# A change to a kernel

A Trainium2 kernel in raw Bass. Each change is traced through the code before it is run; then its result is given, and at the end why.

## The inputs

From the reference program:

~~~python
kernel_name = 'mk_gnn_preln_d4_gnn_r8_1c03f0'
~~~

The reference program's inputs, by name, type and shape:

~~~text
x: float32 [12500, 64]
src: int32 [200000]
dst: int32 [200000]
edge_attr_32: float32 [200000, 32]
edge_type_16: int32 [200000]
L0_gnn_weight: float32 [16, 64, 64]
L0_gnn_h_bias: float32 [64]
L0_gnn_loop_weight: float32 [64, 64]
L1_gnn_W: float32 [64, 128]
L1_gnn_b: float32 [64]
L2_gnn_W1: float32 [160, 128]
L2_gnn_b1: float32 [128]
L2_gnn_W2: float32 [128, 64]
L2_gnn_b2: float32 [64]
L2_gnn_Wn: float32 [64, 64]
L2_gnn_bn: float32 [64]
L3_gnn_u: float32 [256, 64]
L3_gnn_W1: float32 [96, 128]
L3_gnn_b1: float32 [128]
L3_gnn_W2: float32 [192, 64]
L3_gnn_b2: float32 [64]
~~~

## The kernel

This version passes the check below. Parts that the changes do not touch are left out, as marked.

~~~python
from contextlib import ExitStack
import concourse.bass as bass
from concourse import mybir
F32 = mybir.dt.float32
BF16 = mybir.dt.bfloat16
I32 = mybir.dt.int32
ALU = mybir.AluOpType
ACT = mybir.ActivationFunctionType
AX = mybir.AxisListType
DVE_ENGINE = mybir.EngineType.DVE
SP_ENGINE = mybir.EngineType.SP
ACT_ENGINE = mybir.EngineType.Activation
PE_ENGINE = mybir.EngineType.PE
P = 128
D = 64
FE = 32
H = 128
# ... lines 18 to 20 left out
E = 200000
KW = 7
BLK = P * KW
NB = -(-N // BLK)
# ... lines 25 to 27 left out
TILES = 4
GE = P * TILES
PER = 8
SLOTS = 4
ITERS = -(-E // (GE * PER))
G = ITERS * PER
# ... lines 34 to 48 left out
PIECES, PIECE = 4, 25
# ... lines 50 to 56 left out
def make_panels():
    panels, first, at = [], 0, 0
# ... lines 59 to 64 left out
PANELS, TABLE = make_panels()
LATE = 3
SEQUENCE = list(range(LATE, len(PANELS))) + list(range(LATE))
# ... lines 68 to 75 left out
def gnn_program(nc, x, src, dst, edge_attr, edge_type, w_rel, b_rel, w_loop, w_sum, b_sum,
# ... lines 77 to 85 left out
    with ExitStack() as ctx:
        def sb(name, shape, dt=F32, scope=ctx):
            return scope.enter_context(nc.sbuf_tensor(name, shape, dt))
        held = []
        def sem(name):
            held.append(nc.alloc_semaphore(name=name))
            return held[-1]
# ... lines 93 to 114 left out
        ident = sb("ident", [P, P])
# ... lines 116 to 130 left out
        with ExitStack() as early:
# ... lines 132 to 134 left out
            first_nodes(nc, sem, xs, w0_parts, rel_table, ident)
# ... lines 136 to 141 left out
        for layer in range(4):
            layer_phase(nc, sem, layer, env)
# ... lines 144 to 147 left out
def setup(nc, sem, env):
    x, src, dst, edge_type = env["x"], env["src"], env["dst"], env["edge_type"]
    xs, ident, iota, ident_bf = env["xs"], env["ident"], env["iota"], env["ident_bf"]
# ... lines 151 to 157 left out
    loaded = sem("setup_loaded")
# ... lines 159 to 170 left out
    with ExitStack() as scope:
        def sb(name, shape, dt=F32):
            return scope.enter_context(nc.sbuf_tensor(name, shape, dt))
# ... lines 174 to 230 left out
        with nc.Block() as block:
# ... lines 232 to 255 left out
            def _(sp):
# ... lines 257 to 275 left out
                bias = lambda b: b.rearrange("(a f) -> a f", a=1)
# ... lines 277 to 298 left out
                for to, of in loads:
                    sp.dma_start(to, of).then_inc(loaded, 16)
                sp.wait_ge(loaded, 16 * len(loads))
                sp.sem_inc(everything, 1)
            @block.vector
            def _(dve):
# ... lines 305 to 356 left out
                dve.sem_inc(low_ready, 1)
# ... lines 358 to 397 left out
                dve.sem_inc(bad_ready, 1)
# ... lines 399 to 409 left out
                dve.sem_inc(keys_ready, 1)
# ... lines 411 to 444 left out
            def _(pe):
                pe.wait_ge(chain, 1)
                for n, (to, laid, c) in enumerate(lists):
# ... lines 448 to 463 left out
                    for u in range(TILES):
# ... lines 465 to 469 left out
                        elif to is low_key or to is frame_key:
                            r = rows_of(c)
                            last = nc.tensor.transpose(turn[:, 0:r], laid[0:r, c, u * P:(u + 1) * P],
                                                       ident[0:r, 0:r])
                        else:
                            view = laid[:, c, :].rearrange("g (p u) -> g u p", u=TILES)
                            last = nc.tensor.transpose(turn, view[:, u, :], ident[:, :])
                    last.then_inc(turned, 1)
                for c in range(CH):
                    last = nc.tensor.matmul(row_ps[0:NB, c * P:(c + 1) * P], base_wide[:, c, :], ident[:, :],
# ... lines 480 to 482 left out
                for half in range(2):
                    nc.tensor.transpose(w_ps[0:D, half * D:(half + 1) * D],
                                        w_sum_raw[:, half * D:(half + 1) * D],
                                        ident[0:D, 0:D]).then_inc(turned, 1)
                pe.wait_ge(ready_made, 1)
                nc.tensor.matmul(sum_ps[0:1, 64:64 + NB], ready[:, :], ident[0:NB, 0:NB], start=True,
                                 stop=True).then_inc(turned, 1)
            @block.scalar
            def _(act):
                act.wait_ge(edges_loaded, 9 * 16)
                nc.scalar.copy(src_f[:, :, :], raw_src[:, :, :]).then_inc(lists_ready, 1)
                nc.scalar.copy(row_f[:, :, :], raw_typ[:, :, :]).then_inc(lists_ready, 1)
                act.wait_ge(low_ready, 1)
                nc.scalar.copy(low_f[:, :, :], low_i[:, :, :]).then_inc(low_ready, 1)
                for n, (to, _, c) in enumerate(lists):
                    act.wait_ge(turned, n + 1)
                    turned_lists = turn_ps[n % 4][:, :].rearrange("p (u g) -> p u g", u=TILES)
                    if to is low_key or to is frame_key:
                        groups = rows_of(c)
                        nc.scalar.activation(
                            to[:, c * GE:c * GE + groups * TILES].rearrange("p (g u) -> p u g", u=TILES),
                            turned_lists[:, :, 0:groups], ACT.Copy,
                            bias=-1.0 if to is frame_key else 0.0).then_inc(evacuated, 1)
                        continue
                    if to is frame_base:
                        groups = rows_of(c)
                        split = min(max(DOUBLE_1 - c * P, 0), groups)
                        at = c * GE - min(DOUBLE_1, c * P) * TILES // 2
                        parts = [(at, 0, split, 2), (at + split * TILES // 2, split, groups, 1)]
                        parts = [part for part in parts if part[1] < part[2]]
                        for at, g0, g1, tiles in parts:
                            held = TILES // tiles
                            last = nc.scalar.copy(
                                to[:, at:at + (g1 - g0) * held].rearrange("p (g v) -> p v g", v=held),
# ... lines 517 to 519 left out
                    groups = min(P, G - c * P)
                    if c == 0:
                        nc.scalar.activation(
                            to[:, G * TILES:(G + PER) * TILES].rearrange("p (g u) -> p u g", u=TILES),
                            turned_lists[:, :, 0:PER], ACT.Copy,
                            bias=float(-P) if to is rel_dst else 0.0)
                    nc.scalar.copy(
                        to[:, c * GE:c * GE + groups * TILES].rearrange("p (g u) -> p u g", u=TILES),
                        turned_lists[:, :, 0:groups]).then_inc(evacuated, 1)
# ... lines 529 to 541 left out
def first_nodes(nc, sem, xs, w0_parts, table, ident):
# ... lines 543 to 559 left out
    with ExitStack() as scope:
        def sb(n, shape, dt=F32):
            return scope.enter_context(nc.sbuf_tensor("first_" + n, shape, dt))
# ... lines 563 to 576 left out
        with nc.Block() as block:
            @block.tensor
            def _(pe):
                pe.sem_inc(turned, 2)
                pe.sem_inc(own_ready, 1)
                pe.sem_inc(rows_ready, 2 * KW)
                def turn(b, s):
                    pe.wait_ge(h_ready, b + 1)
                    pe.wait_ge(low_ready, b + 1)
                    pe.sem_inc(turn_begun, 1)
                    for k in range(KW):
                        last = nc.tensor.transpose(ht_ps[0:D, k * P:(k + 1) * P], h[s][:, k, :], ident[:, :])
# ... lines 589 to 619 left out
            def _(act):
                act.sem_inc(rows_copied, 2)
# ... lines 622 to 624 left out
                def first_part(b, s):
                    act.wait_ge(rows_ready, (b + 1) * KW)
                    act.wait_ge(turned, b + 3)
                    nc.scalar.copy(ht_ab[s][0:D, :], ht_ps[0:D, 0:BLK]).then_inc(high_ready, 1)
                def copy_rows(b, s, more):
                    for k in range(KW):
# ... lines 631 to 637 left out
                        nc.scalar.copy(rows[k][:, :], row_ps[slot][:, :]).then_inc(rows_copied, 1)
# ... lines 639 to 646 left out
            def _(pool):
                with pool.Fori(0, PAIRS) as q:
                    for s in range(2):
# ... lines 650 to 652 left out
                        pool.sem_inc(copy_begun, 1)
                        nc.gpsimd.tensor_copy(ht_ac[s][0:D, :], ht_ab[s][0:D, :]).then_inc(high_copied, 1)
            @block.vector
            def _(dve):
                dve.sem_inc(own_added, 1)
                dve.sem_inc(low_ready, 1)
                def linker(at):
                    done = [0]
                    def link(ins):
                        done[0] += 1
                        ins.then_inc(step, 1)
                        dve.wait_ge(step, at + done[0])
                    return link
                def normalise(b, s, at):
                    xb = xs[:, bass.ds(b, 1), :].rearrange("p a (k f) -> p (a k) f", k=KW)
                    link = linker(at)
                    norm_steps(nc, link, xb, mean[:, :], rstd[:, :], xc, sq)
                    dve.sem_inc(var_ready, 1)
# ... lines 671 to 673 left out
                    link(nc.vector.scalar_tensor_tensor(
                        out=h[s][:, :, :], in0=xc[:, :, :], scalar=0.0,
                        in1=rstd[:, :].unsqueeze(2).to_broadcast([P, KW, D]), op0=ALU.max, op1=ALU.mult))
                    dve.sem_inc(h_ready, 1)
                def split(b, s, at):
                    link = linker(at)
# ... lines 680 to 686 left out
                    dve.sem_inc(low_ready, 1)
                def add_own(b):
                    xb = xs[:, bass.ds(b, 1), :].rearrange("p a f -> p (a f)")
# ... lines 690 to 705 left out
            def _(sp):
                to = table.rearrange("(b k p r) f -> b k p (r f)", p=P, k=KW, r=RELS)
                for k in range(KW):
                    sp.sem_inc(stored[k], 16)
                with sp.Fori(0, NB) as b:
                    for k in range(KW):
                        sp.wait_ge(rows_copied, b * KW + k + 3)
                        sp.dma_start(to[bass.ds(b, 1), k].rearrange("a p f -> (a p) f"),
# ... lines 714 to 716 left out
def norm_steps(nc, link, xb, mean, var, xc, sq):
    link(nc.vector.tensor_reduce(mean, xb, AX.X, ALU.add))
    link(nc.vector.tensor_scalar(mean, mean, 1.0 / D, None, ALU.mult))
    link(nc.vector.tensor_tensor(xc[:, :, :], xb, mean.unsqueeze(2).to_broadcast([P, KW, D]), ALU.subtract))
# ... lines 721 to 723 left out
def layer_phase(nc, sem, layer, env):
    name = f"layer{layer}_"
    mlp = layer == 2
    final = layer == 3
    dense = layer in (1, 3)
    build = layer == 0
    nxt = layer + 1
    paired = nxt in (1, 3)
    acc = env["acc"]
    table, next_table = env["tables"][layer], env["tables"][nxt]
    pair_table, next_pair = env["pair_tables"][layer], env["pair_tables"][nxt]
    idx = env["idx_rel"] if layer == 0 else env["idx_src"]
    own_weights, sum_weights = env["own_weights"][nxt], env["sum_weights"][layer]
    wp3b, w_edge, share = env["wp3b"], env["w_edge"], env["share"]
    ident, ident_bf, iota = env["ident"], env["ident_bf"], env["iota"]
    xs, rel_dst, edge_attr, out = env["xs"], env["rel_dst"], env["edge_attr"], env["out"]
    counts, frame_base = env["counts"], env["frame_base"]
    low_key, frame_key, count_iota = env["low_key"], env["frame_key"], env["count_iota"]
    control = env["control"][0 if layer == 0 else 1]
    ordered, masked = (env["ordered"][0 if layer == 0 else 1], env["masked"][0 if layer == 0 else 1])
    width = H if mlp else D
    sums = D + FE + 1 if layer == 0 else width
    FIRST = DENSE_1 // PER if dense else 0
    NIT = ITERS - 1 - FIRST
    NG = NIT * PER
    STEPS = PIECES * len(PANELS) if dense else NG
    PARTS = 11
    PART_STEPS = (((0,), (1, 2, 3, 4), (5, 6), (7, 8), (9, 10)) if dense else
                  tuple((part,) for part in range(PARTS)))
    groups_by = [-(-NG * (z + 1) // STEPS) for z in range(STEPS)]
    first_step = {}
    for b in range(NB - 1):
        if not dense:
# ... lines 757 to 768 left out
    for m, b in enumerate(sorted(first_step, key=lambda b: (first_step[b], b))):
        begin = max(first_step[b], free)
        free = begin + len(PART_STEPS)
        for n, parts in enumerate(PART_STEPS):
            parts_at[begin + n] = (parts, b, m)
# ... lines 774 to 778 left out
    gathered = [sem(name + f"gathered{g}") for g in range(PER)]
    sel_ready = sem(name + "sel_ready")
    summed = sem(name + "summed")
    acc_added = sem(name + "acc_added")
    cleared = sem(name + "cleared")
    shifted = sem(name + "shifted")
# ... lines 785 to 791 stand in the diff
        flip_ready = sem(name + "flip_ready")
        pre_ready = sem(name + "pre_ready")
        pre_added = sem(name + "pre_added")
        relu_ready = sem(name + "relu_ready")
    if build:
# ... lines 797 to 804 left out
    if dense:
# ... lines 806 to 811 left out
    SLOT_PER, SLOT, DONE = 1, 1 + PER - SLOTS, 1 + PER
# ... lines 813 to 834 left out
    with ExitStack() as scope:
        def sb(n, shape, dt=F32):
            return scope.enter_context(nc.sbuf_tensor(name + n, shape, dt))
        def ps(n, shape=(P, 512), dt=F32):
            return scope.enter_context(nc.psum_tensor(name + n, list(shape), dt))
        if mlp:
            acc = sb("hidden_acc", [P, ACC_W])
        idx_slot = [sb(f"idx{g}", [P, TILES], I32) for g in range(PER)]
# ... lines 843 to 849 stand in the diff
            sel_bf = [sb(f"sel_bf{j}", [P, TILES, P], BF16) for j in range(SLOTS)]
            sel_t = [sb(f"sel_t{i}", [P, TILES * P]) for i in range(2)]
            attr_t = [sb(f"attr_t{i}", [P, P]) for i in range(2)]
            rcv = [sb(f"rcv{j}", [P, H]) for j in range(SLOTS)]
# ... lines 854 to 860 left out
        stage_rows = {0: D, 1: DEG + 1, 2: H, 3: DEG + 1}[layer]
# ... lines 862 to 876 left out
        ht_ps = ps("ht_ps") if mlp else post_ps
# ... lines 878 to 881 left out
        steps = {0: 9, 1: 12, 2: 10, 3: 1}[layer]
        halves = [range(0, 4), range(4, KW)]
        out_blocks = out[0:(NB - 1) * BLK, :].rearrange("(b k p) f -> b p k f", p=P, k=KW)
        if build:
# ... lines 886 to 906 left out
            for q in range(NG - 4):
                while r < N_PAIRS and sum(weight[:r + 1]) * (NG - 4) <= sum(weight) * (q + 1):
# ... lines 909 to 912 left out
        if dense:
# ... lines 914 to 933 left out
        def load_bases(engine_type, p, group, count=PER, highest=N - 1):
            _, values = nc.values_load_multi_w_load_instructions(
                env["base_row"][0:1, bass.ds(group, count)], engines=[engine_type], min_val=0, max_val=N - 1)
            return [nc.s_assert_within(v + p * P, min_val=0, max_val=highest,
                                       skip_runtime_bounds_check_because="the table is zero where p is not")
                    for v in values]
        def load_ordered(engine_type, group):
            _, values = nc.values_load_multi_w_load_instructions(
                env["ordered_row"][0:1, bass.ds(group, PER)], engines=[engine_type], min_val=0, max_val=NPAD,
                skip_runtime_bounds_check_because="the table holds nodes, or the spare columns behind them")
            return values
        def run(eng, engine_type, edges, nodes, each_pass=None):
# ... lines 946 to 950 left out
            with eng.Fori(0, n_passes) as p:
                with eng.Fori(0, last_block) as b:
                    _, (lo, hi) = nc.values_load_multi_w_load_instructions(
                        schedule[0:1, bass.ds(b, 2)], engines=[engine_type], min_val=0, max_val=ITERS)
                    with eng.If(lo < hi):
                        with eng.Fori(lo, hi) as i:
                            edges(NIT + p * ITERS + i, p, nc.s_assert_within(
                                first + i, min_val=0, max_val=ITERS - 1,
                                skip_runtime_bounds_check_because="the schedule ends at ITERS"))
                    with eng.If(p == n_passes - 1):
                        nodes(nc.s_assert_within(
                            first_block + b, min_val=0, max_val=NB - 1,
                            skip_runtime_bounds_check_because="last_block is at most NB"), static_blocks + b)
                if each_pass:
                    each_pass(p)
        with nc.Block() as block:
            @block.gpsimd
            def _(pool):
                of = table[0] if mlp else table
                def gather_group(q):
                    g, group = q % PER, FIRST * PER + q
                    padding = group * GE >= E
                    pool.wait_ge(summed, q + SLOT_PER)
                    for u in range(1 if padding else TILES):
                        at = group * TILES + u
                        nc.gpsimd.indirect_dma_start(
                            msg[g][:, u, 0:2 * D if dense else width], None, of,
                            bass.IndirectOffsetOnAxis(ap=idx[:, at:at + 1], axis=0),
                        ).then_inc(gathered[g], 16 * TILES if padding else 16)
                def gather_slot(n, r, g):
                    pool.wait_ge(idx_in[g], r * 16 + 16)
                    pool.wait_ge(summed, n * PER + g + SLOT_PER)
                    pool.sem_inc(gather_begun, 1)
                    for u in range(TILES):
                        nc.gpsimd.indirect_dma_start(
                            msg[g][:, u, 0:2 * D if dense else width], None, of,
                            bass.IndirectOffsetOnAxis(ap=idx_slot[g][:, u:u + 1], axis=0),
                        ).then_inc(gathered[g], 16)
                for q in range(NG):
# ... lines 990 to 992 left out
                    with pool.Fori(0, last) as i:
                        for g in range(PER):
                            gather_slot(NIT + p * ITERS + i, p * ITERS + i, g)
            @block.sync
# ... lines 997 to 1014 stand in the diff
                        with sp.If(i < ITERS - 1):
# ... lines 1016 to 1046 stand in the diff
                                 ).then_inc(rcv_in[q % PER], 16)
                def store_frames(k):
                    g0, ng, tiles, fw, at = panel_of(k)
                    w = TILES // tiles * PIECE * fw
                    to = counts[at:at + PIECES * P * ng * w].rearrange("(s p w) -> p s w", s=PIECES, p=P)
# ... lines 1052 to 1055 left out
                def load_piece(s):
                    _, ng, tiles, fw, at = PANELS[SEQUENCE[s // PIECES]]
                    w = ng * TILES // tiles * PIECE * fw
                    of = counts[at:at + PIECES * P * w].rearrange("(s p w) -> s p w", s=PIECES, p=P)
# ... lines 1060 to 1062 left out
                if dense:
# ... lines 1064 to 1069 left out
                if build:
                    for q in range(SLOTS):
                        load_attr_group(q)
                    for q in range(NG):
                        if q + SLOTS < NG:
                            load_attr_group(q + SLOTS)
                        else:
                            load_attr(NIT, first, q + SLOTS - NG, None)
                        for k in range(pairs_before[q] // 2, pairs_before[q + 1] // 2):
                            store_frames(k)
                if dense:
                    for s in range(RING, len(PANELS) * PIECES):
                        load_piece(s)
                if mlp:
                    for q in range(NG):
# ... lines 1085 to 1088 left out
                    bases = load_bases(SP_ENGINE, 0, first * PER, SLOTS)
                    for g in range(SLOTS):
                        load_attr(NIT, first, g, bases[g])
                    sp.sem_inc(branch_begun, 1)
                last = load_last(sp)
                with sp.Fori(0, load_passes(sp)) as p:
                    with sp.Fori(0, last) as j:
                        n = NIT + p * ITERS + j
                        i = nc.s_assert_within(first + j, min_val=0, max_val=ITERS - 1,
                                               skip_runtime_bounds_check_because="first + last is ITERS")
                        bases = load_bases(SP_ENGINE, p, i * PER + SLOTS, highest=NPAD) if mlp else [None] * PER
                        following = sp.snap((i + 1) % ITERS)
# ... lines 1101 to 1107 stand in the diff
                            else:
                                load_attr(n + 1, following, g + SLOTS - PER, bases[g])
                runs = sp.value_load(control["runs"][0:1, 0:1], min_val=1, max_val=MAX_PASSES * ITERS)
                if build:
                    for j in range(STAGES):
                        sp.wait_ge(counts_stored[j], 16 * ((N_PAIRS // 2 - j + STAGES - 1) // STAGES))
                all_idx = sp.snap(runs * 16 + 16)
                all_attr = sp.snap(runs * 16 + (16 * NIT + 16))
# ... lines 1116 to 1122 stand in the diff
            def _(act):
                if mlp:
# ... lines 1125 to 1144 stand in the diff
                    nc.scalar.copy(attr_t[g % 2][:, :], attr_ps)
                    nc.scalar.copy(sel_t[g % 2][:, :], sel_ps).then_inc(flip_ready, 1)
                def widen(g):
                    j = g % SLOTS
                    nc.scalar.copy(sel[j][:, :, :], sel_bf[j][:, :, :])
                def relu(n, g):
                    act.wait_ge(pre_added, n * PER + g + DONE)
                    nc.scalar.activation(msg[g][:, :, :], msg[g][:, :, :], ACT.Relu).then_inc(relu_ready, 1)
                def evacuate(r):
# ... lines 1154 to 1160 left out
                    for z in range(units_of(r)):
# ... lines 1162 to 1164 left out
                        of = of.rearrange("p v (s w) -> p v s w", s=spread)
                        if tiles == 1:
                            part = to[:, 2 * (r % 2):2 * (r % 2) + 2, z * spread:(z + 1) * spread, :]
                        else:
                            part = to[:, r % 2, 2 * z * spread:2 * (z + 1) * spread, :].rearrange(
# ... lines 1170 to 1178 stand in the diff
                            relu(n, t)
                            widen((t + 2) % PER)
                def node_part(part, b, m):
                    if part == 0:
                        act.wait_ge(block_final, m + 1)
                        at = bass.ds(b * BLK, BLK)
                        nc.scalar.copy(stage[0:stage_rows, :], acc[0:stage_rows, at]).then_inc(staged, 1)
                    if part == 1 and final:
                        act.wait_ge(lin_ready, m + 1)
                        half = BLK // 2
                        nc.scalar.copy(lin[:, :].rearrange("p (t c) -> p t c", t=2),
# ... lines 1190 to 1196 left out
                        act.sem_inc(branch_begun, 1)
                        with act.If(b < NB - 1):
                            safe = nc.s_assert_within(b, min_val=0, max_val=NB - 2,
                                                      skip_runtime_bounds_check_because="it is tested")
                            act.dma_start(out_blocks[bass.ds(safe, 1)].rearrange("a p k f -> (a p) k f"),
                                          xs[:, bass.ds(safe, 1), :].rearrange("p a (k f) -> p (a k) f", k=KW)
# ... lines 1203 to 1208 left out
                    if part == 5 and paired:
                        act.wait_ge(h_ready, m + 1)
                        nc.scalar.activation(pair[:, :, 0, :], h[:, :, :], ACT.Copy, scale=HIGH
                                             ).then_inc(pair_high, 1)
                    if part in (6, 8):
# ... lines 1214 to 1216 left out
                        nc.scalar.copy(ht[0:D, w0:w0 + cols], ht_ps[0:D, 0:cols]).then_inc(ht_ready, 1)
                    if part == 8 and paired:
                        act.wait_ge(pair_high, m + 1)
                        act.wait_ge(pair_low, m + 1)
                        act.dma_start(next_pair[bass.ds(b, 1)].rearrange("a p c -> (a p) c"),
                                      pair[:, :, :, :].rearrange("p k t f -> p (k t f)")).then_inc(stored, 16)
                        to = next_table.rearrange("(b k p) f -> b p k f", p=P, k=KW)
                        act.dma_start(to[bass.ds(b, 1)].rearrange("a p k f -> (a p) k f"),
                                      pair[:, :, :, :].rearrange("p k t f -> p k (t f)")).then_inc(stored, 16)
                    if part == 9 and nxt == 2:
                        act.wait_ge(stored, 16 * stores * (m + 1))
                        for k in range(KW):
                            act.wait_ge(rows_ready, m * KW + k + 1)
                            nc.scalar.copy(rows[:, :, k * H:(k + 1) * H],
# ... lines 1231 to 1233 left out
                        for t in range(2):
                            to = next_table[t][0:NPAD, :].rearrange("(b k p) f -> b p k f", p=P, k=KW)
                            act.dma_start(to[bass.ds(b, 1)].rearrange("a p k f -> (a p) k f"),
                                          rows[:, t, :].rearrange("p (k f) -> p k f", k=KW)
                                          ).then_inc(stored, 16)
                def node_parts(parts, b, m):
                    for part in parts:
# ... lines 1241 to 1243 left out
                if mlp:
# ... lines 1245 to 1249 left out
                    for q in range(LAST_STEP):
                        if q + 2 < NG:
                            copy_flipped((q + 2) // PER, (q + 2) % PER)
                        if q < NG:
                            relu(q // PER, q % PER)
                        if q + 2 < NG:
                            widen((q + 2) % PER)
                        if q in parts_at:
                            node_parts(*parts_at[q])
                    for g in range(2):
# ... lines 1260 to 1269 stand in the diff
                            node_parts(*parts_at[q])
                    for q in range(NG, LAST_STEP):
                        if q in parts_at:
                            node_parts(*parts_at[q])
                if dense:
                    for z in range(LAST_STEP):
                        k = z // PIECES - 1
                        if z % PIECES == 0 and 0 <= k < len(PANELS):
# ... lines 1278 to 1282 left out
                            nc.scalar.copy(low_sums[k % 2][:, 0:cols], panel_ps[k % 2][D:P, 0:cols]
# ... lines 1284 to 1306 left out
                act.sem_inc(branch_begun, 1)
            @block.vector
            def _(dve):
                nc.vector.tensor_scalar(window_iota, iota[:, :], masked[:, 0:1], None, ALU.add).then_inc(shifted, 1)
                if layer == 0:
# ... lines 1312 to 1326 left out
                dve.sem_inc(acc_added, 2)
                if mlp:
                    dve.sem_inc(pre_added, PER)
                dve.wait_ge(shifted, 1)
                dve.wait_ge(cleared, 1)
                def select(n, i, g, span=P):
                    j = g % SLOTS
                    dve.wait_ge(summed, n * PER + g + SLOT)
                    rel = rel_dst[:, bass.ds((i * PER + g) * TILES, TILES)]
                    to = sel_bf[j] if mlp else sel[j]
                    nc.vector.tensor_tensor(to[:, :, 0:span], rel.unsqueeze(2).to_broadcast([P, TILES, span]),
                                            window_iota[:, 0:span].unsqueeze(1).to_broadcast([P, TILES, span]),
                                            ALU.is_equal).then_inc(sel_ready, 1)
                def add_sender(n, g):
                    dve.wait_ge(pre_ready, n * PER + g + 1 + SLOTS)
                    dve.wait_ge(gathered[g], (n + 1) * TILES * 16)
                    rows_of = msg[g][:, :, :].rearrange("p u f -> p (u f)")
                    nc.vector.tensor_tensor(rows_of, pre_ps[g % 2][:, :], rows_of, ALU.add).then_inc(pre_added, 1)
                def select_group(q):
                    select(q // PER, FIRST + q // PER, q % PER, P if mlp else span_of(FIRST * PER + q))
                def add_sums(n, g, base, span=P):
                    dve.wait_ge(summed, n * PER + g + DONE)
                    dve.wait_ge(acc_added, n * PER + g + 2)
                    to = acc[0:sums, bass.ds(base, span)]
                    nc.vector.tensor_tensor(to, to, sum_ps[g % 2][0:sums, 0:span], ALU.add).then_inc(acc_added, 1)
                def edges(n, p, i):
                    if mlp:
# ... lines 1354 to 1369 left out
                def make_hot(r):
                    (_, fw), j = shape_of(r), r % HOT
                    if r % 2 == 0:
# ... lines 1373 to 1375 left out
                        nc.vector.tensor_tensor(
                            low_hot[k % HOT][:, :, :],
                            low_key[:, k * TILES:(k + 1) * TILES].unsqueeze(2).to_broadcast([P, TILES, P]),
                            window_iota.unsqueeze(1).to_broadcast([P, TILES, P]), ALU.is_equal)
# ... lines 1380 to 1409 left out
                def add_frames(k, s):
                    g0, _, tiles, fw, _ = PANELS[SEQUENCE[k]]
                    at = g0 * TILES // tiles if tiles == 2 else g0 * TILES - DOUBLE_1 * TILES // 2
                    begin, end = frames_by(k, s), frames_by(k, s + 1)
                    dve.wait_ge(combined, k + 1)
                    for t in range(begin, end):
                        if (t - begin) % LOADED == 0:
                            count = min(LOADED, end - t)
                            _, bases = nc.values_load_multi_w_load_instructions(
                                frame_base[0:1, bass.ds(at + t, count)], engines=[DVE_ENGINE],
                                min_val=0, max_val=NPAD, skip_runtime_bounds_check_because="the table holds "
                                "nodes of the first eight blocks, or the spare columns behind all nodes")
                        to = acc[0:D, bass.ds(bases[(t - begin) % LOADED], fw)]
# ... lines 1423 to 1426 left out
                def node_part(part, b, m):
                    xb = xs[:, bass.ds(b, 1), :].rearrange("p a (k f) -> p (a k) f", k=KW)
# ... lines 1429 to 1439 left out
                    if part == 0:
                        dve.sem_inc(block_final, 1)
                    if part == 2:
                        if nxt == 2:
                            dve.wait_ge(rows_copied, m * KW + 2)
                            link(nc.vector.tensor_scalar(ht[DEG:DEG + 1, :],
                                                         acc[DEG:DEG + 1, bass.ds(b * BLK, BLK)],
# ... lines 1447 to 1449 left out
                        share_b = share[:, bass.ds(b, 1), :].rearrange("p a k -> p (a k)").unsqueeze(2)
                        if nxt == 2:
                            link(nc.vector.tensor_scalar(share_b, add[:, :, D:D + 1], 1.0, None, ALU.max))
                            dve.sem_inc(branch_begun, 1)
                            link(nc.vector.reciprocal(share_b, share_b))
                        if mlp:
# ... lines 1456 to 1459 left out
                        dve.sem_inc(x_posted, 1)
                    if final:
                        return
                    if part == 2:
                        norm_steps(nc, link, xb, mean[:, :], rstd[:, :], xc, sq)
                        dve.sem_inc(var_ready, 1)
                    if part == 4:
# ... lines 1467 to 1470 left out
                        nc.vector.scalar_tensor_tensor(
                            out=h[:, :, :], in0=xc[:, :, :], scalar=0.0,
                            in1=rstd[:, :].unsqueeze(2).to_broadcast([P, KW, D]), op0=ALU.max,
# ... lines 1474 to 1479 left out
                    if part == 10:
                        dve.wait_ge(own_ready, m + 1)
                        add_to_x(own_ps[:, 0:KW * D].rearrange("p (k f) -> p k f", k=KW))
                        dve.sem_inc(branch_begun, 1)
                def node_parts(parts, b, m):
                    for part in parts:
# ... lines 1486 to 1493 left out
                if mlp:
                    for q in range(3):
                        select_group(q)
                    for q in range(LAST_STEP):
                        if q % PER == 0 and q < NG:
                            next_bases = load_ordered(DVE_ENGINE, q)
                        if q < NG:
                            add_sender(q // PER, q % PER)
                        if q + 3 < NG:
                            select_group(q + 3)
                        if 0 < q <= NG:
                            add_sums((q - 1) // PER, (q - 1) % PER, bases[(q - 1) % PER])
                        if q % PER == 0 and q < NG:
                            bases = next_bases
                        if q in parts_at:
                            if parts_at[q][0][0] == 0:
                                dve.wait_ge(acc_added, min(q, NG) + 2)
                            node_parts(*parts_at[q])
                if build:
                    certs = [0]
                    select_group(0)
                    for q in range(NG):
                        if q % PER == 0:
                            bases = load_ordered(DVE_ENGINE, FIRST * PER + q)
                        if q + 1 < NG:
# ... lines 1519 to 1531 left out
                    dve.wait_ge(acc_added, NG + 2)
                    for q in range(NG, LAST_STEP):
                        if q in parts_at:
                            node_parts(*parts_at[q])
                if dense:
# ... lines 1537 to 1563 left out
                dve.wait_ge(acc_added, NG + 2)
                nc.vector.tensor_copy(window_iota, iota[:, :]).then_inc(shifted, 1)
                dve.wait_ge(shifted, 2)
                if mlp:
# ... lines 1568 to 1582 left out
                    later, later_masked = env["ordered"][1], env["masked"][1]
                    control_link(nc.vector.tensor_scalar(later[:, :], post_ps[:, 0:1], 0.0, ordered[:, 0:1],
                                                         ALU.is_equal, ALU.mult))
                    make_control(nc, control_link, env["control"][1], later, later_masked, last_f,
                                 env["passes_f"], env["schedule"])
# ... lines 1588 to 1593 stand in the diff
                def flip(n, g):
                    j = g % SLOTS
                    pe.wait_ge(sel_ready, n * PER + g + 1)
                    pe.wait_ge(attr_in[g], n * 16 + 16)
                    pe.wait_ge(flip_ready, n * PER + g + 1)
                    for u in range(TILES):
                        nc.tensor.transpose(sel_ps[:, u * P:(u + 1) * P], sel_bf[j][:, u, :], ident_bf[:, :])
                    nc.tensor.transpose(attr_ps, attr[j][:, :], ident[:, :]).then_inc(flipped, 1)
                def hidden(n, g):
                    j = g % SLOTS
                    pe.wait_ge(flip_ready, n * PER + g + 2)
                    pe.wait_ge(rcv_in[g], n * 16 + 16)
# ... lines 1606 to 1608 left out
                    for u in range(TILES):
                        last = nc.tensor.matmul(pre_ps[g % 2][:, u * H:(u + 1) * H],
                                                sel_t[g % 2][:, u * P:(u + 1) * P], rcv[j][:, :],
                                                start=False, stop=u == TILES - 1)
                    last.then_inc(pre_ready, 1)
                def sum_up(n, g, span=P):
                    j = g % SLOTS
                    pe.wait_ge(acc_added, n * PER + g + 1)
                    if mlp:
                        pe.wait_ge(relu_ready, n * PER + g + 1)
                    else:
# ... lines 1620 to 1626 stand in the diff
                                                start=n_part == 0, stop=n_part == len(parts) - 1)
                    last.then_inc(summed, 1)
                def edges(n, p, i):
                    for t in range(PER):
                        if mlp:
# ... lines 1632 to 1650 left out
                def multiply_piece(k, s):
# ... lines 1652 to 1655 left out
                    at = k * PIECES + s
                    pe.wait_ge(piece_in[at % RING], 16 * (at // RING) + 16)
                    held = piece[at % RING][:, 0:count * PIECE * fw].rearrange("p (t h f) -> p t h f", t=count,
# ... lines 1659 to 1665 left out
                def node_part(part, b, m):
                    if part == 1:
                        sums_at, weights, k_rows = stage, sum_weights, D + 1 if layer == 0 else stage_rows
# ... lines 1669 to 1685 left out
                    if part in (5, 7):
# ... lines 1687 to 1689 left out
                        pe.sem_inc(turn_begun, 1)
                        for k in halves[t]:
                            at = (k - halves[t][0]) * P
                            last = nc.tensor.transpose(ht_ps[0:D, at:at + P], h[:, k, :], ident[:, :])
# ... lines 1694 to 1706 left out
                def node_parts(parts, b, m):
                    for part in parts:
# ... lines 1709 to 1711 left out
                if mlp:
# ... lines 1713 to 1719 left out
                    for q in range(LAST_STEP):
                        if q + 2 < NG:
                            flip_group(q + 2)
                        if q + 1 < NG:
                            hidden_group(q + 1)
                        if q < NG:
# ... lines 1726 to 1731 left out
                if build:
                    for q in range(LAST_STEP):
                        if q < NG:
# ... lines 1735 to 1739 left out
                if dense:
# ... lines 1741 to 1772 left out
~~~

## The check

Each version is built for the chip and then run in the instruction-level simulator with its race detector on. The run must end, and the outputs must be finite and agree with the reference within bounds. A version can fail by a data race, a semaphore race, a deadlock, NaN or inf, wrong values, a read of memory that it has not written, or a refusal by the build. The simulator fills memory that was never written with NaN and refuses most reads of bytes that still belong to an earlier tile.

## Change 1, to the kernel above

~~~diff
--- before.py
+++ after.py
@@ -785,7 +785,7 @@
     if layer in (0, 2):
         attr_in = [sem(name + f"attr_in{g}") for g in range(PER)]
     if layer == 0:
-        attr_ready = sem(name + "attr_ready")
+        ones_placed = sem(name + "ones_placed")
     if mlp:
         rcv_in = [sem(name + f"rcv_in{g}") for g in range(PER)]
         flipped = sem(name + "flipped")
@@ -843,7 +843,7 @@
         msg = [sb(f"msg{g}", [P, TILES, 2 * D], F16) if dense else
                sb(f"msg{g}", [P, TILES, P if layer == 0 else width]) for g in range(PER)]
         sel = [sb(f"sel{j}", [P, TILES, P], F16 if dense else F32) for j in range(SLOTS)]
-        attr = [sb(f"attr{j}", [P, TILES * FE]) for j in range(SLOTS)] if layer in (0, 2) else None
+        attr = [sb(f"attr{j}", [P, TILES * FE]) for j in range(SLOTS)] if mlp else None
         if mlp:
             sum_ps = [ps(f"sum_ps{i}") for i in range(2)]
             window_iota = ps("window_iota")[:, 0:P]
@@ -997,18 +997,25 @@
             def _(sp):
                 full = E // GE
                 tail_parts = (E - full * GE) // TILES
-                groups = edge_attr[0:full * GE, :].rearrange("(g p u) f -> g p (u f)", p=P, u=TILES)
+                groups = edge_attr[0:full * GE, :].rearrange("(g p u) f -> g p u f", p=P, u=TILES)
                 def load_idx(i, g):
                     sp.dma_start(idx_slot[g][:, :],
                                  idx[:, bass.ds((i * PER + g) * TILES, TILES)]).then_inc(idx_in[g], 16)
+                def attr_at(g, parts=P):
+                    if mlp:
+                        return attr[g % SLOTS][0:parts, :].rearrange("p (u f) -> p u f", u=TILES)
+                    return msg[g][0:parts, :, D:D + FE]
+                def attr_free(number):
+                    if mlp:
+                        sp.wait_ge(flipped, number + 1)
+                    else:
+                        sp.wait_ge(summed, number + SLOT_PER)
                 def load_attr(n, i, g, base):
-                    j = g % SLOTS
-                    sp.wait_ge(flipped if mlp else attr_ready, n * PER + g + 1)
+                    attr_free(n * PER + g)
                     if (ITERS - 1) * PER + g < full:
                         at = nc.s_assert_within(i * PER + g, min_val=0, max_val=full - 1,
                                                 skip_runtime_bounds_check_because="i is below ITERS")
-                        sp.dma_start(attr[j][:, :],
-                                     groups[bass.ds(at, 1)].rearrange("a p f -> (a p) f")
+                        sp.dma_start(attr_at(g), groups[bass.ds(at, 1)].rearrange("a p u f -> (a p) u f")
                                      ).then_inc(attr_in[g], 16)
                     else:
                         sp.sem_inc(branch_begun, 1)
@@ -1016,31 +1023,28 @@
                             safe = nc.s_assert_within(
                                 i * PER + g, min_val=0, max_val=full - 1,
                                 skip_runtime_bounds_check_because="i is below the last iteration")
-                            sp.dma_start(attr[j][:, :],
-                                         groups[bass.ds(safe, 1)].rearrange("a p f -> (a p) f")
+                            sp.dma_start(attr_at(g), groups[bass.ds(safe, 1)].rearrange("a p u f -> (a p) u f")
                                          ).then_inc(attr_in[g], 16)
                         with sp.Else():
                             if (ITERS - 1) * PER + g == full:
-                                sp.dma_start(attr[j][0:tail_parts, :],
-                                             edge_attr[full * GE:E, :].rearrange("(p u) f -> p (u f)",
-                                                                                 u=TILES)
+                                sp.dma_start(attr_at(g, tail_parts),
+                                             edge_attr[full * GE:E, :].rearrange("(p u) f -> p u f", u=TILES)
                                              ).then_inc(attr_in[g], 16)
                             else:
-                                sp.dma_start(attr[j][:, :], groups[full - 1]).then_inc(attr_in[g], 16)
+                                sp.dma_start(attr_at(g), groups[full - 1]).then_inc(attr_in[g], 16)
                     if mlp:
                         sp.wait_ge(pre_ready, n * PER + g + 1)
-                        sp.dma_start(rcv[j][:, :],
+                        sp.dma_start(rcv[g % SLOTS][:, :],
                                      table[1][bass.ds(base, P), :]).then_inc(rcv_in[g], 16)
                 def load_attr_group(q):
                     g, group = q % PER, FIRST * PER + q
-                    j = g % SLOTS
-                    sp.wait_ge(flipped if mlp else attr_ready, q + 1)
+                    attr_free(q)
                     if group == full:
-                        sp.dma_start(attr[j][0:tail_parts, :],
-                                     edge_attr[full * GE:E, :].rearrange("(p u) f -> p (u f)", u=TILES)
+                        sp.dma_start(attr_at(g, tail_parts),
+                                     edge_attr[full * GE:E, :].rearrange("(p u) f -> p u f", u=TILES)
                                      ).then_inc(attr_in[g], 16)
                     else:
-                        sp.dma_start(attr[j][:, :], groups[min(group, full - 1)]).then_inc(attr_in[g], 16)
+                        sp.dma_start(attr_at(g), groups[min(group, full - 1)]).then_inc(attr_in[g], 16)
                 def load_rcv_group(q, base):
                     sp.wait_ge(pre_ready, q + 1)
                     sp.dma_start(rcv[q % SLOTS][:, :], table[1][bass.ds(base, P), :]
@@ -1101,7 +1105,7 @@
                         for g in range(PER):
                             sp.wait_ge(gathered[g], (n + 1) * TILES * 16)
                             load_idx(i + 1, g)
-                            if attr is None:
+                            if dense:
                                 continue
                             if g + SLOTS < PER:
                                 load_attr(n, i, g + SLOTS, bases[g])
@@ -1116,7 +1120,7 @@
                 for loaded in idx_in:
                     sp.wait_ge(loaded, all_idx)
                 sp.sem_inc(branch_begun, 1)
-                for loaded in (attr_in[0:SLOTS] if attr else []) + (rcv_in[0:SLOTS] if mlp else []):
+                for loaded in ([] if dense else attr_in[0:SLOTS]) + (rcv_in[0:SLOTS] if mlp else []):
                     sp.wait_ge(loaded, all_attr)
                 sp.sem_inc(branch_begun, 1)
             @block.scalar
@@ -1125,20 +1129,14 @@
                     act.sem_inc(flip_ready, 1)
                 act.sem_inc(stored, 16 * stores)
                 if layer == 0:
-                    act.sem_inc(attr_ready, SLOTS)
                     for g in range(PER):
                         nc.scalar.activation(msg[g][:, :, D + FE:D + FE + 1],
-                                             ident[:, 0:TILES].unsqueeze(2), ACT.Copy, bias=1.0, scale=0.0)
+                                             ident[:, 0:TILES].unsqueeze(2), ACT.Copy, bias=1.0, scale=0.0
+                                             ).then_inc(ones_placed, 1)
                 if not final:
                     act.sem_inc(ht_ready, 1)
                 if nxt == 2:
                     act.sem_inc(rows_copied, 2)
-                def place_attr(n, g):
-                    j = g % SLOTS
-                    act.wait_ge(attr_in[g], n * 16 + 16)
-                    act.wait_ge(summed, n * PER + g + SLOT_PER)
-                    nc.scalar.copy(msg[g][:, :, D:D + FE],
-                                   attr[j][:, :].rearrange("p (u f) -> p u f", u=TILES)).then_inc(attr_ready, 1)
                 def copy_flipped(n, g):
                     act.wait_ge(flipped, n * PER + g + 1 + SLOTS)
                     act.wait_ge(pre_ready, n * PER + g + 3)
@@ -1170,9 +1168,6 @@
                                 "p (v s) w -> p v s w", v=2)
                         nc.scalar.copy(part, of, saturate=False).then_inc(evacuated, 1)
                 def edges(n, p, i):
-                    if layer == 0:
-                        for g in range(PER):
-                            place_attr(n, g)
                     if mlp:
                         for t in range(PER):
                             copy_flipped(n + (t + 2) // PER, (t + 2) % PER)
@@ -1260,10 +1255,7 @@
                         copy_flipped(NIT, g)
                         widen(g)
                 if build:
-                    place_attr(0, 0)
                     for q in range(NG):
-                        if q + 1 < NG:
-                            place_attr((q + 1) // PER, (q + 1) % PER)
                         for r in range(pairs_before[q], pairs_before[q + 1]):
                             evacuate(r)
                         if q in parts_at:
@@ -1588,6 +1580,8 @@
             @block.tensor
             def _(pe):
                 pe.sem_inc(summed, PER)
+                if layer == 0:
+                    pe.wait_ge(ones_placed, PER)
                 if mlp:
                     pe.sem_inc(flipped, SLOTS)
                     pe.sem_inc(pre_ready, SLOTS)
@@ -1620,7 +1614,7 @@
                         pe.wait_ge(sel_ready, n * PER + g + 1)
                         pe.wait_ge(gathered[g], (n + 1) * TILES * 16)
                     if layer == 0:
-                        pe.wait_ge(attr_ready, n * PER + g + 1 + SLOTS)
+                        pe.wait_ge(attr_in[g], n * 16 + 16)
                     parts = [(u, t * D, t * D + sums) for u in range(TILES) for t in range(2 if dense else 1)]
                     for n_part, (u, c0, c1) in enumerate(parts):
                         last = nc.tensor.matmul(sum_ps[g % 2][0:sums, 0:span], msg[g][:, u, c0:c1], sel[j][:, u, 0:span],
~~~

### Trace

Step 1. Hunks in order.
- 785: semaphore `attr_ready` becomes `ones_placed`, layer 0 only.
- 843: `attr` tiles exist only for `mlp` (layer 2).
- 997 and 1016: edge attributes are viewed as `g p u f`. `attr_at` names `msg[g][0:parts, :, D:D + FE]` in layer 0. `attr_free` waits on `summed` there and on `flipped` in layer 2.
- 1101 and 1116: tests on `attr` become tests on `dense`.
- 1125, 1170, 1260: ACT loses `place_attr`, and its ones writes increment `ones_placed`.
- 1588: PE waits `ones_placed` for PER.
- 1620: PE waits `attr_in[g]` instead of `attr_ready`.

Step 2. Constants. GE = 512, ITERS = ceil(200000/4096) = 49, full = 390, and tail_parts = (200000 - 199680)/4 = 80. Layer 0 has FIRST = 0, NIT = 48, NG = 384, SLOT_PER = 1, SLOTS = 4 and PER = 8. `sums` = 64 + 32 + 1 = 97.

Step 3. Is each attribute DMA legal? The destination is [128, 4, 32] with partition as dim 0, u stepping 128 elements, and the last dim contiguous (128 bytes). The source is [128, 4, 32] with steps 128, 32, 1; with `a` of size 1, `(a p)` merges. The tail is 320 rows as [80, 4, 32] against `msg[6][0:80, :, 64:96]`. The layer-0 `msg` uses the default F32, matching the earlier F32 staging, so SP issues no cast, which the Trainium skill's DMA page reserves for the GpSimd queue. The DMA makes 512 runs, far below the 65,535 descriptors per engine. The shapes and dtypes agree.

Step 4. Can an attribute DMA overwrite a slot still being read? `pe.sem_inc(summed, PER)` gives 8, and each `sum_up` adds one. Group q writes `msg[q % 8]`, last used by q-8, which is finished at 8 + (q-8) + 1 = q+1.
- `attr_free(q)` waits for exactly q + 1.
- q = 0..7 want 1..8, met by the initial 8.
- q = 8 wants 9, so group 0 is summed.
- q = 383 wants 384, so group 375 is summed.
The increment rides on the last matmul, and the tensor-engine page says matmuls complete in program order. The old reads are therefore finished.

Step 5. Does PE see the data? `sum_up(n, g)` waits `attr_in[g]` for n*16 + 16.
- Slot 0 receives group 0 (16), group 8 (32), up to group 376 (48*16 = 768). `load_attr(NIT, first, 0, None)` then brings 784, which is what n = 48 asks for.
- Slot 6, n = 48: the dynamic load at g = 2 (g + SLOTS = 6) is its 49th increment of 16, giving 784.
Two DMAs on one semaphore could let early increments satisfy a wait, as the DMA page warns. Here the next DMA of a slot starts only after its earlier group is summed, and that sum already waited for the full 16. At most one is in flight per semaphore, so no mixed count can arise.

Step 6. Do the writers within one `msg` tile overlap? Gathers write columns 0:64 (`width` = D), attributes 64:96, and ones column 96 in each u. The bytes are disjoint in every row of 128, so no order is needed among them. PE reads 0:97, with waits on `gathered[g]`, `attr_in[g]` and `ones_placed`.

Step 7. Are the ones ordered before the first matmul now that the ACT chain is gone? Each of eight activations carries `.then_inc(ones_placed, 1)`, and PE waits for 8 before its loops. ACT's visible earlier instruction is only a semaphore increment, so it cannot block. No later write touches column 96, so one wait serves the whole layer.

Step 8. Is anything unwritten on the tail? Group 390 fills partitions 0..79 of `msg[6]` columns 64:96. Partitions 80..127 keep group 382's attributes, finite and written in the static phase. Group 391 reloads `groups[full - 1]` in full. The selector supplies zeros where an edge is padding: the setup's relative index is biased by -P there, though part of that code is left out. Finite times zero adds nothing.

Step 9. Deadlock in the static loop? SP at q waits for group q-4 summed before loading q+4, then runs `store_frames`. Group q-4 needs its own attributes, issued at SP step q-8, and Pool, DVE and PE work. If `store_frames` depends on ACT's evacuation at step q, PE may need attributes through q, issued at step q-4; through q+4 are out already. The slack is four groups. The inner waits of `store_frames` and `evacuate` are left out.

Step 10. Deadlock in the dynamic loop? First trip, n = 48, g = 0: `gathered[0]` needs group 376 summed and the index loaded. Then `load_idx`, then `attr_free(388)` wants 389, group 380 summed, whose attributes were loaded statically. At g = 4 the load is number 392, wanting 393, so group 384 summed; its attributes came from the static prefetch and its gather was already awaited at g = 0. A middle trip shifts by 8. On the last, `following` wraps to 0 and slots 0..3 prefetch once more. No wait on SP depends on something SP issues later.

Step 11. The end waits. Slots 0..3 receive 48 static loads, one prefetch and one per dynamic run: 16*48 + 16 + 16*runs, equal to `all_attr`. Slots 4..7 have no trailing prefetch, and PE waited for their last loads. `[] if dense else` keeps the same list for layers 0 and 2.

Step 12. What did removing `place_attr` take from ACT and PE? It took ACT's waits on `attr_in` and `summed`, and PE's implied knowledge of ACT progress. `node_part` part 0 keeps `act.wait_ge(block_final, m + 1)`, and `evacuate` increments `evacuated`. PE's waits around panel banks are left out, so whether an ordering leaned on `attr_ready` cannot be read; nothing printed does. ACT's `edges` is empty in layer 0, leaving only loop control and `nodes`, which is gated by semaphores rather than by loop pacing.

Step 13. Layer 2. `attr_at(g)` is `attr[g % SLOTS]` viewed as [P, 4, 32], the same bytes; `attr_free` waits `flipped` for number + 1; `rcv[g % SLOTS]` replaces `rcv[j]`. The mapping is unchanged. In layer 0 `attr` is None, and all printed uses are `flip` or guarded by `mlp`. Layer 0 loses 2 KiB per partition, so space does not grow.

Step 14. Weighing. The riskiest new access is the direct DMA into `msg[g][:, :, 64:96]`; `sp.wait_ge(summed, number + SLOT_PER)` closes its reuse and `pe.wait_ge(attr_in[g], n * 16 + 16)` closes its read. The remaining doubt is an ordering in unseen PSUM code. The forecast is that the version passes.

Verdict before the run: it passes the check (chance of passing: 88 in 100).

### Result

The version passed the check. It also gave the right result on a Trainium2 chip.

## Why change 1 passed

A near version failed with a data race:

~~~text
RaceCondition: Single-core race (core 0)
READ(layer0_msg0) without proper synchronization with prior op WRITE(layer0_msg0) which is Activation instruction #155, but this READ is only synchronized with Activation instructions through #154.
Prior Instruction I-8361 : ACT Activation out=[dt.float32@layer0_msg0_set+96:[[512, 128], [128, 4]]] in=[dt.float32@ident_set:[[128, 128], [1, 4]], 1, 0, 0] func=ActivationFunctionType.Copy 
[cut]
~~~

From that version to this one:

~~~diff
--- before.py
+++ after.py
@@ -785,4 +785,6 @@
     if layer in (0, 2):
         attr_in = [sem(name + f"attr_in{g}") for g in range(PER)]
+    if layer == 0:
+        ones_placed = sem(name + "ones_placed")
     if mlp:
         rcv_in = [sem(name + f"rcv_in{g}") for g in range(PER)]
@@ -1130,5 +1132,6 @@
                     for g in range(PER):
                         nc.scalar.activation(msg[g][:, :, D + FE:D + FE + 1],
-                                             ident[:, 0:TILES].unsqueeze(2), ACT.Copy, bias=1.0, scale=0.0)
+                                             ident[:, 0:TILES].unsqueeze(2), ACT.Copy, bias=1.0, scale=0.0
+                                             ).then_inc(ones_placed, 1)
                 if not final:
                     act.sem_inc(ht_ready, 1)
@@ -1578,4 +1581,6 @@
             def _(pe):
                 pe.sem_inc(summed, PER)
+                if layer == 0:
+                    pe.wait_ge(ones_placed, PER)
                 if mlp:
                     pe.sem_inc(flipped, SLOTS)
~~~

Before the change, the ones in column 96 of each `msg[g]` needed no semaphore of their own. ACT wrote them, then `place_attr` ran later on the same queue and ended in `.then_inc(attr_ready, 1)`. PE waited `pe.wait_ge(attr_ready, n * PER + g + 1 + SLOTS)`, so meeting that wait also covered the older ACT writes.

Loading attributes straight into `msg` by DMA removes that link. `attr_in` is incremented by the DMA, and the first of these DMAs, which SP issues without having waited for ACT's ones writes, say nothing about those writes. The near version shows the result: the write I-8361 at `layer0_msg0_set+96` (Activation #155) is read while the reader is synchronized with ACT only through #154. The cut message does not name the reader; it is likely the `sum_up` matmul over columns 0:97.

Here each of the eight activations has `.then_inc(ones_placed, 1)`, and PE runs `pe.wait_ge(ones_placed, PER)` before its loops. Nothing printed rewrites column 96, so one wait serves the whole layer. The deciding rule is that engines are ordered only through semaphores (the Trainium skill's architecture page); the message confirms it for this pair. The other risk, DMA over a slot still in use, is closed by `sp.wait_ge(summed, number + SLOT_PER)`.

The trace in hindsight. The forecast was right. Step 7 decided it: eight increments against a wait for 8, with no later write to column 96. Steps 4 and 5 recount correctly (q + 1; 784 at n = 48).

Step 8 is false in "the setup's relative index is biased by -P there". G is 49 × 8 = 392, and the printed bias covers `G * TILES:(G + PER) * TILES`, groups 392 to 399, not the padding in 390 and 391. What zeroes those is left out; the pass leaves no sign of a fault there.

Steps 9 and 12 rested on left-out waits in `store_frames`, `evacuate` and the panel code. The pass settles both doubts for the simulator, and the correct chip run agrees.

To carry over. When a copy through a compute engine is replaced by a DMA straight into the tile, list every earlier write of that engine that the removed copy's semaphore also covered, and check that each is still covered by an increment which the reader waits for, or by a barrier.
